# A change to a kernel

A Trainium2 kernel in Tile for eight cores. Each change is traced through the code before it is run; then its result is given, and at the end why.

## The inputs

From the reference program:

~~~python
kernel_name = 'mk_adaln_d1_jaxref_r4_ee35c0'
~~~

The reference program's inputs, by name, type and shape, before any split over the cores:

~~~text
L0_attn_x: bfloat16 [2, 2048, 256]
L0_attn_Wq: bfloat16 [256, 1024]
L0_attn_Wk: bfloat16 [256, 1024]
L0_attn_Wv: bfloat16 [256, 1024]
L0_attn_Wo: bfloat16 [1024, 256]
L0_ffn_g1: bfloat16 [256]
L0_ffn_g2: bfloat16 [256]
L0_ffn_Wq: bfloat16 [256, 256]
L0_ffn_Wkc: bfloat16 [64, 256]
L0_ffn_Wvc: bfloat16 [64, 256]
L0_ffn_Wo: bfloat16 [256, 256]
L0_ffn_Wr: bfloat16 [8, 256]
L0_ffn_expert_bias: bfloat16 [8]
L0_ffn_sW1: bfloat16 [256, 256]
L0_ffn_sW2: bfloat16 [256, 256]
L0_ffn_sW3: bfloat16 [256, 256]
L0_ffn_eW1: bfloat16 [8, 256, 256]
L0_ffn_eW2: bfloat16 [8, 256, 256]
L0_ffn_eW3: bfloat16 [8, 256, 256]
L0_c: bfloat16 [2, 256]
L0_wmod: bfloat16 [256, 1536]
~~~

## The kernel

This version passes the check below.

~~~python
from contextlib import ExitStack
import numpy as np
import ml_dtypes
import concourse.bass as bass
import concourse.tile as tile
from concourse import mybir
from concourse.libnrt import PhysicalAddress, get_dma_mask_from_physical, logical_to_physical_core_id
from concourse.kernels.custom_comms.mesh import tile_mesh_allgather_device
DT = mybir.dt
F32, BF, F16 = DT.float32, DT.bfloat16, DT.float16
AF = mybir.ActivationFunctionType
ALU = mybir.AluOpType
AX = mybir.AxisListType
GROUPS = [list(range(8))]
SAME = all(
    logical_to_physical_core_id(lg, n, trn_type="TRN2") == logical_to_physical_core_id(lg, n + 2, trn_type="TRN2")
    for lg in range(128)
    for n in range(2)
)
ALL = ("core_a", "core_b", "hbm")
def input_shard_spec():
    return {
        "L0_c": ("core_a", None),
        "L0_ffn_eW1": (ALL, None, None),
        "L0_ffn_eW2": (ALL, None, None),
        "L0_ffn_eW3": (ALL, None, None),
    }
def _tables():
    key = np.arange(128)[:, None]
    qry = np.arange(64)[None, :]
    band = np.where((key >= qry) & (key <= qry + 64), 0.0, -1e30).astype(np.float32)
    bt = np.concatenate([band.T, band.T], 0)
    masks = np.tile(bt[None, :, None, :], (8, 1, 8, 1))
    for r in (0, 4):
        masks[r, :, 0, :64] = -1e30
    return masks.reshape(8 * 128, 1024).astype(ml_dtypes.bfloat16)
def kernel(tc, ins, outs):
    nc = tc.nc
    out = outs[0]
    PS = bass.MemoryType.PSUM
    pid = nc.partition_id()
    masks_d = nc.inline_tensor(_tables(), name="band_masks")
    id_d = nc.inline_tensor(np.eye(128, dtype=np.float32), name="ident_f32")
    idb_d = nc.inline_tensor(np.eye(128).astype(ml_dtypes.bfloat16), name="ident_bf")
    sel_np = np.zeros((8, 8, 128), np.float32)
    for e in range(8):
        sel_np[e, e, :] = 1.0
    sel_d = nc.inline_tensor(sel_np.reshape(8, 1024).astype(ml_dtypes.bfloat16), name="sel_rows")
    with ExitStack() as ctx:
        per = ctx.enter_context(tc.tile_pool(name="per", bufs=1))
        T = lambda name, shape, d: per.tile(shape, d, name=name)
        xf = ins["L0_attn_x"].rearrange("b s d -> (b s) d")
        x_u = T("x_u", [128, 5, 256], BF)
        nc.sync.dma_start(
            out=x_u[:, 1:4, :],
            in_=xf[bass.ds(pid * 512 + 64, 384), :].rearrange("(j p) d -> p j d", p=128),
        )
        nc.sync.dma_start(out=x_u[0:64, 4, :], in_=xf[bass.ds(pid * 512 + 448, 64), :])
        nc.sync.dma_start(out=x_u[0:64, 0, :], in_=xf[bass.ds((pid * 512 + 4032) % 4096, 64), :])
        nc.sync.dma_start(out=x_u[64:128, 0, :], in_=xf[bass.ds(pid * 512, 64), :])
        cT = T("cT", [128, 2], BF)
        nc.scalar.dma_start(out=cT[:], in_=ins["L0_c"].rearrange("o (k p) -> p (o k)", p=128))
        wmod = T("wmod", [128, 2, 1536], BF)
        wm_v = ins["L0_wmod"].rearrange("(k p) n -> p k n", p=128)
        id32 = T("id32", [128, 128], F32)
        nc.scalar.dma_start(out=id32[:], in_=id_d[:, :])
        nc.scalar.dma_start(out=wmod[:, :, 0:512], in_=wm_v[:, :, 0:512])
        wqkv = [T("a" + n, [128, 2, 1024], BF) for n in ("Wq", "Wk", "Wv")]
        for q, n, eng in ((2, "Wv", nc.sync), (0, "Wq", nc.scalar), (1, "Wk", nc.sync)):
            eng.dma_start(out=wqkv[q][:], in_=ins["L0_attn_" + n].rearrange("(k p) n -> p k n", p=128))
        idb = T("idb", [128, 128], BF)
        nc.scalar.dma_start(out=idb[:], in_=idb_d[:, :])
        maskT = T("maskT", [128, 8, 128], BF)
        nc.sync.dma_start(
            out=maskT[:], in_=masks_d[bass.ds(pid * 128, 128), :].rearrange("p (b n) -> p b n", b=8)
        )
        eraw = T("eraw", [128, 3, 2, 256], BF)
        for m, n in enumerate(("eW1", "eW3", "eW2")):
            nc.sync.dma_start(
                out=eraw[:, m], in_=ins["L0_ffn_" + n].rearrange("e (k p) n -> p (e k) n", p=128)
            )
        sraw = T("sraw", [128, 5, 2, 256], BF)
        for m, n in enumerate(("sW1", "sW3", "sW2", "Wq", "Wo")):
            nc.sync.dma_start(
                out=sraw[:, m], in_=ins["L0_ffn_" + n].rearrange("(k p) n -> p k n", p=128)
            )
        aWo = T("aWo", [128, 8, 256], BF)
        nc.sync.dma_start(out=aWo[:], in_=ins["L0_attn_Wo"].rearrange("(k p) n -> p k n", p=128))
        x_t = T("x_t", [128, 4, 256], BF)
        nc.sync.dma_start(
            out=x_t[:], in_=xf[bass.ds(pid * 512, 512), :].rearrange("(j p) d -> p j d", p=128)
        )
        nc.sync.dma_start(out=wmod[:, :, 512:1536], in_=wm_v[:, :, 512:1536])
        kvraw = T("kvraw", [128, 256], BF)
        nc.sync.dma_start(out=kvraw[0:64, :], in_=ins["L0_ffn_Wkc"][:, :])
        nc.sync.dma_start(out=kvraw[64:128, :], in_=ins["L0_ffn_Wvc"][:, :])
        wr_raw = T("wr_raw", [8, 256], BF)
        nc.sync.dma_start(out=wr_raw[:], in_=ins["L0_ffn_Wr"][:, :])
        g12 = T("g12", [128, 2, 2], BF)
        nc.sync.dma_start(out=g12[:, 0, :], in_=ins["L0_ffn_g1"].rearrange("(k p) -> p k", p=128))
        nc.sync.dma_start(out=g12[:, 1, :], in_=ins["L0_ffn_g2"].rearrange("(k p) -> p k", p=128))
        ebias = T("ebias", [128, 8], BF)
        nc.sync.dma_start(
            out=ebias[:], in_=ins["L0_ffn_expert_bias"].rearrange("(o e) -> o e", o=1).to_broadcast([128, 8])
        )
        selr = T("selr", [8, 8, 128], BF)
        nc.sync.dma_start(out=selr[:], in_=sel_d.rearrange("p (e q) -> p e q", e=8))
        ewT = T("ewT", [128, 8, 1536], BF)
        swT = T("swT", [128, 5, 2, 256], BF)
        wkT = T("wkT", [128, 2, 128], BF)
        wvT = T("wvT", [128, 2, 64], BF)
        wrT = T("wrT", [128, 2, 8], BF)
        g32 = T("g32", [128, 2, 2], F32)
        modB = T("modB", [128, 4, 256], F32)
        modC = T("modC", [128, 4], F32)
        x1 = T("x1", [128, 4, 256], F32)
        X = T("X", [128, 4, 256], F32)
        oT_hi = T("oT_hi", [128, 8, 512], BF)
        oT_lo = T("oT_lo", [128, 8, 512], BF)
        shift2 = T("shift2", [128, 1], F32)
        nc.vector.memset(shift2[:], -48.0)
        nhalf = T("nhalf", [128, 8], F32)
        nc.vector.memset(nhalf[:], -0.5)
        npre = T("npre", [128, 8], F32)
        nc.gpsimd.tensor_tensor(npre[:, 0:1], nhalf[:, 0:1], nhalf[:, 0:1], ALU.mult)
        eye2 = T("eye2", [128, 64], BF)
        ones = T("ones", [128, 1], F32)
        nc.vector.memset(ones[:], 1.0)
        FIVE = [mybir.EngineType.PE, mybir.EngineType.Activation, mybir.EngineType.DVE, mybir.EngineType.Pool, mybir.EngineType.SP]
        def in_range(den, n, bank):
            ok = T(f"ok{n}", [128, n], F32)
            nc.vector.tensor_scalar(ok[:], den, 1e-25, None, ALU.is_ge)
            nc.vector.scalar_tensor_tensor(ok[:], den, 1e30, ok[:], ALU.is_le, ALU.mult)
            tot = T(f"tot{n}", [128, 1], F32)
            nc.vector.reduce_sum(tot[:], ok[:], axis=AX.X)
            pf = bank([1, 1], F32)
            nc.tensor.matmul(pf[:], tot[:], ones[:], start=True, stop=True)
            cnt = T(f"cnt{n}", [1, 1], DT.int32)
            nc.vector.tensor_scalar(cnt[:], pf[:], 128.0 * n - 0.5, None, ALU.is_le)
            return cnt
        def rsqrt(o, var, eps, w):
            n = var.shape[-1]
            l = w.tile([128, 8], F32, name="lnv")
            nc.vector.tensor_scalar_add(l[:, 0:n], var, eps)
            nc.gpsimd.tensor_tensor(o, l[:, 0:n], nhalf[:, 0:n], ALU.pow)
        kv_mine = T("kv_mine", [128, 1284], BF)
        kv_rest = T("kv_rest", [128, 3, 1284], BF)
        fence = T("fence", [128, 1], F32)
        nc.vector.memset(fence[:], 0.0)
        v16 = kv_mine[:, 1024:1284].bitcast(F16).rearrange("p (j d) -> p j d", d=65)
        def kv_exchange():
            with tc.collective(replica_groups=GROUPS, shared_outs=[kv_rest[:], fence[:]], sems=2) as cc:
                arrived, passed = cc.sems
                met = cc.remote_sem_update_broadcast(passed).ins
                for arm in tc.SwitchCoreId([mybir.EngineType.Pool], n=256 if SAME else 512):
                    rank = arm.logical % 8
                    mine = logical_to_physical_core_id(arm.logical, arm.node_id_4, trn_type="TRN2")
                    free = 0xFFFF
                    for d in (1, 2, 3):
                        mate = (rank // 4) * 4 + (rank + d) % 4
                        ph = logical_to_physical_core_id(arm.logical - rank + mate, arm.node_id_4, trn_type="TRN2")
                        ok = get_dma_mask_from_physical(mine, ph) & free
                        use = sum(1 << e for e in [e for e in range(16) if ok >> e & 1][:5])
                        assert bin(use).count("1") == 5
                        free &= ~use
                        pa = PhysicalAddress.from_phys(ph)
                        cc.remote_dma(
                            kv_rest[:, 3 - d, :], kv_mine[:], remote_sem=arrived, pid=pa.pnc, routing_id=pa.rid,
                            dma_engine_mask=use,
                        )
                cc.wait_inc(arrived, 15, acquire=[kv_rest[:]])
                cc.wait_inc(passed, met.remote_sem_inc(), acquire=[fence[:]])
        ENG = {mybir.EngineType.PE, mybir.EngineType.Activation, mybir.EngineType.DVE}
        with (
            tc.tile_pool(name="w1", bufs=2) as wk,
            tc.tile_pool(name="pA", bufs=1, space=PS) as pp,
        ):
            two = lambda t: pp.tile([128, 2, 512], F32, name=t)
            one = lambda t: pp.tile([128, 512], F32, name=t)
            with tc.tile_pool(name="a1", bufs=1) as a1, tc.manual_schedule(engines=ENG):
                warm = wk.tile([128, 1], F32, name="warm")
                nc.scalar.activation(warm[:], shift2[:], AF.Exp)
                st = wk.tile([128, 5, 6], F32, name="st")
                mv = wk.tile([128, 5, 2], F32, name="mv")
                nc.vector.memset(mv[:], 1.0)
                for j in (1, 2, 3, 4, 0):
                    n = 128 if j < 4 else 64
                    nc.vector.bn_stats(st[0:n, j, :], x_u[0:n, j, :])
                    nc.vector.bn_aggr(mv[0:n, j, :], st[0:n, j, :])
                rs = wk.tile([128, 5], F32, name="rs")
                rsqrt(rs[:], mv[:, :, 1], 1e-5, wk)
                c32 = wk.tile([128, 2], F32, name="c32")
                nc.vector.tensor_copy(c32[:], cT[:])
                s32 = wk.tile([128, 2], F32, name="s32")
                nc.scalar.activation(s32[:], c32[:], AF.Exp, scale=-1.0)
                nc.vector.tensor_scalar_add(s32[:], s32[:], 1.0)
                nc.vector.reciprocal(s32[:], s32[:])
                nc.vector.tensor_mul(s32[:], s32[:], c32[:])
                s3 = wk.tile([128, 2, 3], BF, name="s3")
                for i in range(3):
                    nc.vector.tensor_copy(s3[:, :, i], s32[:])
                    if i < 2:
                        nc.vector.tensor_sub(s32[:], s32[:], s3[:, :, i])
                sB = a1.tile([128, 2, 3, 128], BF, name="sB")
                nc.gpsimd.tensor_copy(sB[:], s3[:].unsqueeze(3).to_broadcast([128, 2, 3, 128]))
                pc = one("tr")
                for q in range(4):
                    for k in range(2):
                        nc.tensor.matmul(
                            pc[:, 4 * q : 4 * q + 3], wmod[:, k, q * 128 : q * 128 + 128], s3[:, k, :],
                            start=(k == 0), stop=(k == 1),
                        )
                xn = a1.tile([128, 5, 256], F32, name="xn")
                h32 = xn[:].rearrange("p a b -> p (a b)")[:, 0:1152].rearrange("p (k n) -> p k n", k=2)
                h_hi = a1.tile([128, 2, 576], BF, name="h_hi")
                h_lo = a1.tile([128, 2, 576], BF, name="h_lo")
                hp = [two("A"), two("B")]
                for j in range(5):
                    n = 128 if j < 4 else 64
                    nc.vector.tensor_scalar(
                        xn[0:n, j, :], x_u[0:n, j, :], mv[0:n, j, 0:1], rs[0:n, j : j + 1], ALU.subtract, ALU.mult
                    )
                    for k in range(2):
                        dst = hp[k][:, 0, j * 128 : j * 128 + 128] if j < 4 else hp[k][:, 1, 0:64]
                        nc.tensor.transpose(dst, xn[0:n, j, k * 128 : k * 128 + 128], id32[0:n, 0:n])
                pcv = pc[:, 0:16].rearrange("p (q t) -> p q t", t=4)[:, :, 0:3]
                nc.vector.reduce_sum(modC[:], pcv, axis=AX.X)
                nc.vector.tensor_scalar_add(modC[:, 2:4], modC[:, 2:4], 1.0)
                for k in range(2):
                    flat = hp[k][:].rearrange("p a b -> p (a b)")[:, 0:576]
                    nc.scalar.activation(
                        h32[:, k, :], flat, AF.Identity, scale=modC[:, 2 + k : 3 + k], bias=modC[:, k : k + 1]
                    )
                    nc.vector.tensor_copy(h_hi[:, k, :], h32[:, k, :])
                    nc.vector.tensor_sub(h_lo[:, k, :], h32[:, k, :], h_hi[:, k, :])
                nc.gpsimd.memset(v16[:, :, 64:65], 1.0)
                v_hi = a1.tile([128, 5, 16, 65], BF, name="v_hi")
                v_lo = a1.tile([128, 5, 16, 64], BF, name="v_lo")
                vo_hi = a1.tile([128, 4, 16, 65], BF, name="vo_hi")
                vo_lo = a1.tile([128, 4, 16, 64], BF, name="vo_lo")
                nc.gpsimd.memset(v_hi[:, :, :, 64:65], 1.0)
                for j in range(5):
                    n = 128 if j < 4 else 64
                    pv = two("CAB"[j % 3])
                    for half in range(2):
                        i = 0
                        for hh in (h_hi, h_lo):
                            for k in range(2):
                                nc.tensor.matmul(
                                    pv[0:n, half, :], hh[:, k, j * 128 : j * 128 + n],
                                    wqkv[2][:, k, half * 512 : half * 512 + 512], start=(i == 0), stop=(i == 3),
                                )
                                i += 1
                    src = pv[0:n].rearrange("p a (h d) -> p (a h) d", d=64)
                    nc.scalar.copy(v_hi[0:n, j, :, 0:64], src)
                    nc.vector.tensor_sub(v_lo[0:n, j], src, v_hi[0:n, j, :, 0:64])
                for j in range(4):
                    nc.sync.dma_start(out=vo_hi[0:64, j], in_=v_hi[64:128, j])
                    nc.sync.dma_start(out=vo_hi[64:128, j], in_=v_hi[0:64, j + 1])
                    nc.sync.dma_start(out=vo_lo[0:64, j], in_=v_lo[64:128, j])
                    nc.sync.dma_start(out=vo_lo[64:128, j], in_=v_lo[0:64, j + 1])
                nc.gpsimd.tensor_copy(g32[:], g12[:])
                ew_mine = a1.tile([128, 3, 2, 256], BF, name="ew_mine")
                def transpose_w(dst, src):
                    pt = pp.tile([128, 2, 256], BF, name="tr")
                    for a in range(2):
                        for b in range(2):
                            nc.tensor.transpose(
                                pt[:, b, a * 128 : a * 128 + 128], src[:, a, b * 128 : b * 128 + 128], idb[:]
                            )
                    nc.vector.tensor_copy(dst, pt[:])
                def transpose_small():
                    pt = pp.tile([128, 2, 256], BF, name="tr")
                    for b in range(2):
                        nc.tensor.transpose(pt[:, b, 0:128], kvraw[:, b * 128 : b * 128 + 128], idb[:])
                        nc.tensor.transpose(pt[:, b, 128:136], wr_raw[:, b * 128 : b * 128 + 128], idb[0:8, 0:8])
                    nc.vector.tensor_copy(wkT[:, :, 0:64], pt[:, :, 0:64])
                    nc.vector.tensor_copy(wkT[:, :, 64:128], pt[:, :, 0:64])
                    nc.vector.tensor_copy(wvT[:], pt[:, :, 64:128])
                    nc.vector.tensor_copy(wrT[:], pt[:, :, 128:136])
                nc.gpsimd.tensor_copy(eye2[0:64, :], idb[0:64, 0:64])
                nc.gpsimd.tensor_copy(eye2[64:128, :], idb[64:128, 64:128])
                fill = [lambda m=m: transpose_w(ew_mine[:, m], eraw[:, m]) for m in range(3)]
                fill += [lambda m=m: transpose_w(swT[:, m], sraw[:, m]) for m in range(5)] + [transpose_small]
                Q, K, PT, OT = {}, {}, {}, {}
                def proj(p):
                    cs = slice(p * 128, p * 128 + 128)
                    pq = one("pq")
                    i = 0
                    for hh in (h_hi, h_lo):
                        for k in range(2):
                            nc.tensor.matmul(pq[:], wqkv[0][:, k, cs], hh[:, k, 64:576], start=(i == 0), stop=(i == 3))
                            i += 1
                    pk = two("A")
                    for half in range(2):
                        i = 0
                        for hh in (h_hi, h_lo):
                            for k in range(2):
                                nc.tensor.matmul(
                                    pk[:, half, 0:288], wqkv[1][:, k, cs], hh[:, k, half * 288 : half * 288 + 288],
                                    start=(i == 0), stop=(i == 3),
                                )
                                i += 1
                    q_hi = wk.tile([128, 512], BF, name="q_hi")
                    q_lo = wk.tile([128, 512], BF, name="q_lo")
                    nc.scalar.copy(q_hi[:], pq[:])
                    nc.vector.tensor_sub(q_lo[:], pq[:], q_hi[:])
                    k_hi = wk.tile([128, 576], BF, name="k_hi")
                    k_lo = wk.tile([128, 576], BF, name="k_lo")
                    kh2 = lambda t: t[:].rearrange("p (a b) -> p a b", a=2)
                    nc.scalar.copy(kh2(k_hi), pk[:, :, 0:288])
                    nc.vector.tensor_sub(kh2(k_lo), pk[:, :, 0:288], kh2(k_hi))
                    Q[p], K[p] = (q_hi, q_lo), (k_hi, k_lo)
                def scores(p):
                    (q_hi, q_lo), (k_hi, k_lo) = Q[p], K[p]
                    S = two("B")
                    for b in range(8):
                        bs = slice(b * 64, b * 64 + 64)
                        ks = slice(b * 64, b * 64 + 128)
                        for ti in range(4):
                            for a in range(2):
                                r = slice(64 * a, 64 * a + 64)
                                lhs, rhs = (
                                    (maskT[r, b, :], eye2[r, :]),
                                    (k_hi[r, ks], q_hi[r, bs]),
                                    (k_hi[r, ks], q_lo[r, bs]),
                                    (k_lo[r, ks], q_hi[r, bs]),
                                )[ti]
                                nc.tensor.matmul(
                                    S[:, a, bs], lhs, rhs, start=(ti == 0), stop=(ti == 3), skip_group_check=True
                                )
                    P = wk.tile([128, 2, 512], F32, name="P")
                    nc.scalar.activation(P[:], S[:], AF.Exp, scale=0.125)
                    P_hi = P[:].rearrange("p a b -> p (a b)").bitcast(BF).rearrange("p (a b t) -> p a b t", a=2, t=2)[:, :, :, 1]
                    P_lo = wk.tile([128, 2, 512], BF, name="P_lo")
                    nc.gpsimd.tensor_sub(P_lo[:], P[:], P_hi)
                    PT[p] = (P_hi, P_lo)
                def av(p):
                    P_hi, P_lo = PT[p]
                    O = two("C")
                    for a in range(2):
                        h = 2 * p + a
                        for b2 in range(4):
                            for ti in range(3):
                                for par in range(2):
                                    b = 2 * b2 + par
                                    vh = (vo_hi if par else v_hi)[:, b2, h, :]
                                    vl = (vo_lo if par else v_lo)[:, b2, h, :]
                                    r = slice(64 * par, 64 * par + 64)
                                    bs = slice(b * 64, b * 64 + 64)
                                    lhs, rhs = ((P_hi, vh), (P_hi, vl), (P_lo, vh))[ti]
                                    w = 64 if ti == 1 else 65
                                    nc.tensor.matmul(
                                        O[r, a, b2 * 65 : b2 * 65 + w], lhs[:, a, bs], rhs,
                                        start=(ti == 0), stop=(ti == 2), skip_group_check=True,
                                    )
                    Ov = O[:, :, 0:260].rearrange("p a (i d) -> p a i d", d=65)
                    rd = wk.tile([128, 2, 4, 1], F32, name="rd")
                    nc.vector.reciprocal(rd[:], Ov[:, :, :, 64:65])
                    o32 = wk.tile([128, 4, 2, 64], F32, name="o32")
                    for a in range(2):
                        nc.vector.tensor_mul(
                            o32[:, :, a, :], Ov[:, a, :, 0:64], rd[:, a].to_broadcast([128, 4, 64])
                        )
                    OT[p] = o32
                def otr(p):
                    pt2 = one("tr")
                    for i in range(4):
                        nc.tensor.transpose(
                            pt2[:, i * 128 : i * 128 + 128], OT[p][:, i].rearrange("p a d -> p (a d)"), id32[:]
                        )
                    nc.scalar.copy(oT_hi[:, p, :], pt2[:])
                    nc.vector.tensor_sub(oT_lo[:, p, :], pt2[:], oT_hi[:, p, :])
                for it in range(11):
                    if it < 8:
                        proj(it)
                    if it < len(fill):
                        fill[it]()
                    if 0 <= it - 1 < 8:
                        scores(it - 1)
                    if 0 <= it - 2 < 8:
                        av(it - 2)
                    if 0 <= it - 3 < 8:
                        otr(it - 3)
                    if it == 8:
                        pm = two("A")
                        for half in range(2):
                            i = 0
                            for k in range(2):
                                for t in range(3):
                                    nc.tensor.matmul(
                                        pm[:, half, :], sB[:, k, t, :],
                                        wmod[:, k, 512 + half * 512 : 1024 + half * 512],
                                        start=(i == 0), stop=(i == 5),
                                    )
                                    i += 1
                        nc.scalar.copy(modB[:], pm[:].rearrange("p a (s d) -> p (a s) d", d=256))
                        nc.vector.tensor_scalar_add(modB[:, 2, :], modB[:, 2, :], 1.0)
                        for s in (0, 3):
                            sg = wk.tile([128, 256], F32, name="sg")
                            nc.vector.tensor_scalar(sg[:], modB[:, s, :], 0.0, 2.0, ALU.is_ge, ALU.mult)
                            nc.scalar.activation(modB[:, s, :], modB[:, s, :], AF.Abs)
                            nc.vector.tensor_scalar(modB[:, s, :], modB[:, s, :], 0.25, None, ALU.max)
                            nc.vector.scalar_tensor_tensor(
                                modB[:, s, :], sg[:], -1.0, modB[:, s, :], ALU.add, ALU.mult
                            )
                    if it == 2:
                        tile_mesh_allgather_device(
                            tc, ewT[:], ew_mine[:].rearrange("p m k n -> p (m k n)"), "R p f -> S p R f",
                            replica_groups=GROUPS,
                        )
            with tc.tile_pool(name="a2", bufs=1) as a1, tc.manual_schedule(engines=ENG):
                mv2 = a1.tile([128, 4, 2], F32, name="mv2")
                st2 = a1.tile([128, 4, 6], F32, name="st2")
                ms = a1.tile([128, 4], F32, name="ms")
                rs2 = a1.tile([128, 4], F32, name="rs2")
                rs3 = a1.tile([128, 4], F32, name="rs3")
                n_hi = a1.tile([128, 2, 512], BF, name="n_hi")
                n_lo = a1.tile([128, 2, 512], BF, name="n_lo")
                np_ = [one("pq"), one("tr")]
                xr = [a1.tile([128, 256], F32, name=f"xr{i}") for i in range(4)]
                def ln_a(i):
                    px = two("ABCA"[i])
                    n = 0
                    for p in range(8):
                        for oo in (oT_hi, oT_lo):
                            nc.tensor.matmul(
                                px[:, 0, 0:256], oo[:, p, i * 128 : i * 128 + 128], aWo[:, p, :],
                                start=(n == 0), stop=(n == 15),
                            )
                            n += 1
                    nc.vector.tensor_mul(x1[:, i, :], px[:, 0, 0:256], modB[:, 0, :])
                    nc.vector.tensor_add(x1[:, i, :], x1[:, i, :], x_t[:, i, :])
                    nc.vector.bn_stats(st2[:, i, :], x1[:, i, :])
                    nc.vector.bn_aggr(mv2[:, i, :], st2[:, i, :])
                    rsqrt(rs2[:, i : i + 1], mv2[:, i, 1:2], 1e-5, wk)
                def ln_b(i):
                    t = wk.tile([128, 256], F32, name="lt")
                    nc.vector.scalar_tensor_tensor(
                        t[:], x1[:, i, :], mv2[:, i, 0:1], modB[:, 2, :], ALU.subtract, ALU.mult
                    )
                    nc.vector.scalar_tensor_tensor(
                        X[:, i, :], t[:], rs2[:, i : i + 1], modB[:, 1, :], ALU.mult, ALU.add
                    )
                    junk = wk.tile([128, 256], F32, name="junk")
                    nc.scalar.activation(
                        junk[:], X[:, i, :], AF.Square, scale=1.0 / 16.0, accum_out=ms[:, i : i + 1]
                    )
                def ln_c(i):
                    rsqrt(rs3[:, i : i + 1], ms[:, i : i + 1], 1e-6, wk)
                def ln_d(i):
                    nc.vector.tensor_scalar(xr[i][:], X[:, i, :], rs3[:, i : i + 1], None, ALU.mult)
                    for k in range(2):
                        nc.tensor.transpose(
                            np_[k][:, i * 128 : i * 128 + 128], xr[i][:, k * 128 : k * 128 + 128], id32[:]
                        )
                for i in range(8):
                    if i < 4:
                        ln_a(i)
                    if 0 <= i - 1 < 4:
                        ln_b(i - 1)
                    if 0 <= i - 2 < 4:
                        ln_c(i - 2)
                    if 0 <= i - 3 < 4:
                        ln_d(i - 3)
                for k in range(2):
                    nc.scalar.activation(n_hi[:, k, :], np_[k][:], AF.Copy, scale=g32[:, 0, k : k + 1])
                    nc.vector.scalar_tensor_tensor(
                        n_lo[:, k, :], np_[k][:], g32[:, 0, k : k + 1], n_hi[:, k, :], ALU.mult, ALU.subtract
                    )
                def proj2(dst, w, cols):
                    i = 0
                    for hh in (n_hi, n_lo):
                        for k in range(2):
                            nc.tensor.matmul(dst, w[:, k, cols], hh[:, k, :], start=(i == 0), stop=(i == 3))
                            i += 1
                pk2 = two("B")
                proj2(pk2[:, 0, :], wkT, slice(0, 128))
                pv2 = two("C")
                for j in range(4):
                    i = 0
                    for hh in (n_hi, n_lo):
                        for k in range(2):
                            nc.tensor.matmul(
                                pv2[:, 0, j * 64 : j * 64 + 64], hh[:, k, j * 128 : j * 128 + 128], wvT[:, k, :],
                                start=(i == 0), stop=(i == 3),
                            )
                            i += 1
                nc.scalar.copy(kv_mine[:, 0:512], pk2[:, 0, :])
                nc.vector.tensor_sub(kv_mine[:, 512:1024], pk2[:, 0, :], kv_mine[:, 0:512])
                nc.scalar.copy(v16[:, :, 0:64], pv2[:, 0, 0:256].rearrange("p (j d) -> p j d", d=64))
                kv_exchange()
                q2_hi = T("q2_hi", [128, 2, 512], BF)
                q2_lo = T("q2_lo", [128, 2, 512], BF)
                for m in range(2):
                    pq2 = two("AB"[m])
                    proj2(pq2[:, 0, :], swT[:, 3], slice(m * 128, m * 128 + 128))
                    nc.scalar.copy(q2_hi[:, m, :], pq2[:, 0, :])
                    nc.vector.tensor_sub(q2_lo[:, m, :], pq2[:, 0, :], q2_hi[:, m, :])
        late = ctx.enter_context(tc.tile_pool(name="late", bufs=1))
        L_ = lambda name, shape, d: late.tile(shape, d, name=name)
        o2 = L_("o2", [128, 2, 4, 128], F16)
        X2 = L_("X2", [128, 4, 256], F32)
        R = L_("R", [128, 4, 256], F32)
        xfT = L_("xfT", [128, 2, 512], F16)
        xfl = L_("xfl", [128, 2, 512], F16)
        combT = L_("combT", [8, 512], BF)
        id16 = L_("id16", [128, 128], F16)
        efull = L_("efull", [128, 16], F32)
        nc.gpsimd.tensor_copy(id16[:], idb[:])
        nc.gpsimd.memset(efull[:], float(np.e))
        res = [L_(f"res{h}", [128, 512], BF) for h in range(2)]
        gat = [L_(f"gat{h}", [128, 8, 512], BF) for h in range(2)]
        den2 = L_("den2", [128, 2, 8], F32)
        KV = [kv_mine[:, :]] + [kv_rest[:, d, :] for d in range(3)]
        of = out.rearrange("b s d -> (b s) d").rearrange("(r i p) d -> p r i d", i=4, p=128)
        with (
            tc.tile_pool(name="w2", bufs=4) as wk,
            tc.tile_pool(name="wg", bufs=1) as wg,
            tc.tile_pool(name="pg", bufs=2, space=PS) as pg,
        ):
            gl = lambda shape, d: pg.tile(shape, d, name="gl")
            def glue(h):
                hs = slice(h * 256, h * 256 + 256)
                hi = slice(2 * h, 2 * h + 2)
                g = {}
                t = lambda name, shape, d=F32: wg.tile(shape, d, name=name)
                def s0():
                    pt = gl([128, 2, 2, 128], F16)
                    for i in range(2):
                        for k in range(2):
                            nc.tensor.transpose(pt[:, i, k, :], o2[:, k, 2 * h + i, :], id16[:])
                    g["oT"] = t("oT", [128, 2, 2, 128], F16)
                    nc.vector.tensor_copy(g["oT"][:], pt[:])
                def s1():
                    px = gl([128, 2, 256], F32)
                    for i in range(2):
                        for k in range(2):
                            nc.tensor.matmul(
                                px[:, i, :], g["oT"][:, i, k, :], swT[:, 4, k, :], start=(k == 0), stop=(k == 1)
                            )
                    nc.vector.tensor_add(X2[:, hi, :], px[:], X[:, hi, :])
                    ms = t("ms", [128, 2])
                    for i in range(2):
                        junk = t("junk", [128, 256])
                        nc.scalar.activation(
                            junk[:], X2[:, 2 * h + i, :], AF.Square, scale=1.0 / 16.0, accum_out=ms[:, i : i + 1]
                        )
                    nc.gpsimd.tensor_mul(R[:, hi, :], X2[:, hi, :], modB[:, 3:4, :].to_broadcast([128, 2, 256]))
                    nc.gpsimd.tensor_add(R[:, hi, :], R[:, hi, :], x1[:, hi, :])
                    g["ms"] = ms
                def s1b():
                    g["rs"] = t("rs", [128, 2])
                    rsqrt(g["rs"][:], g["ms"][:], 1e-6, wg)
                def s1c():
                    xr = t("xr", [128, 2, 256])
                    for i in range(2):
                        nc.vector.tensor_scalar(
                            xr[:, i, :], X2[:, 2 * h + i, :], g["rs"][:, i : i + 1], None, ALU.mult
                        )
                    g["xr"] = xr
                def s2():
                    pn = gl([128, 2, 256], F32)
                    for i in range(2):
                        for k in range(2):
                            nc.tensor.transpose(
                                pn[:, k, i * 128 : i * 128 + 128], g["xr"][:, i, k * 128 : k * 128 + 128], id32[:]
                            )
                    for k in range(2):
                        gk = g32[:, 1, k : k + 1]
                        nc.vector.tensor_scalar(xfT[:, k, hs], pn[:, k, :], gk, None, ALU.mult)
                        nc.vector.scalar_tensor_tensor(
                            xfl[:, k, hs], pn[:, k, :], gk, xfT[:, k, hs], ALU.mult, ALU.subtract
                        )
                def s3():
                    lg = gl([128, 2, 8], F32)
                    for i in range(2):
                        n = 0
                        for xx in (xfT, xfl):
                            for k in range(2):
                                c = h * 256 + i * 128
                                nc.tensor.matmul(
                                    lg[:, i, :], xx[:, k, c : c + 128], wrT[:, k, :], start=(n == 0), stop=(n == 3)
                                )
                                n += 1
                    L = t("L", [128, 2, 8])
                    nc.vector.tensor_add(L[:], lg[:], ebias[:].unsqueeze(1).to_broadcast([128, 2, 8]))
                    mx = t("mx", [128, 2, 1])
                    nc.vector.reduce_max(mx[:], L[:], axis=AX.X)
                    nc.vector.tensor_sub(L[:], L[:], mx[:].to_broadcast([128, 2, 8]))
                    Le = t("Le", [128, 2, 8])
                    nc.gpsimd.tensor_tensor(
                        Le[:], efull[:].rearrange("p (a b) -> p a b", a=2), L[:], ALU.pow
                    )
                    g["L"] = Le
                def s3b():
                    L = g["L"]
                    sm = t("sm", [128, 2, 1])
                    nc.vector.reduce_sum(sm[:], L[:], axis=AX.X)
                    nc.vector.reciprocal(sm[:], sm[:])
                    nc.vector.tensor_mul(L[:], L[:], sm[:].to_broadcast([128, 2, 8]))
                    t8 = t("t8", [128, 2, 8])
                    for i in range(2):
                        nc.vector.max(t8[:, i, :], L[:, i, :])
                    dw = t("dw", [128, 2, 1])
                    nc.vector.tensor_sub(dw[:], t8[:, :, 0:1], t8[:, :, 1:2])
                    w2_ = t("w2_", [128, 2, 1])
                    nc.gpsimd.tensor_tensor(w2_[:], efull[:, 0:2].unsqueeze(2), dw[:], ALU.pow)
                    g["t8"], g["w2"], g["dw"] = t8, w2_, dw
                def s3c():
                    L, t8, w2_, dw = g["L"], g["t8"], g["w2"], g["dw"]
                    bc = lambda v: v.to_broadcast([128, 2, 8])
                    comb = t("comb", [128, 2, 8])
                    nc.vector.tensor_scalar_add(w2_[:], w2_[:], 1.0)
                    nc.vector.reciprocal(w2_[:], w2_[:])
                    nc.vector.tensor_scalar(dw[:], w2_[:], -2.0, 1.0, ALU.mult, ALU.add)
                    nc.vector.tensor_tensor(comb[:], L[:], bc(t8[:, :, 0:1]), ALU.is_equal)
                    nc.vector.tensor_mul(comb[:], comb[:], bc(dw[:]))
                    nc.vector.tensor_add(comb[:], comb[:], bc(w2_[:]))
                    nc.vector.tensor_tensor(L[:], L[:], bc(t8[:, :, 1:2]), ALU.is_ge)
                    nc.vector.tensor_mul(comb[:], comb[:], L[:])
                    g["comb"] = comb
                def s4():
                    pct = gl([8, 256], F32)
                    for i in range(2):
                        nc.tensor.transpose(pct[:, i * 128 : i * 128 + 128], g["comb"][:, i, :], id32[:])
                    nc.vector.tensor_copy(combT[:, hs], pct[:])
                return dict(s0=s0, s1=s1, s1b=s1b, s1c=s1c, s2=s2, s3=s3, s3b=s3b, s3c=s3c, s4=s4)
            G0, G1 = glue(0), glue(1)
            with (
                tc.tile_pool(name="ps2", bufs=2, space=PS) as pb,
                tc.tile_pool(name="po2", bufs=1, space=PS) as po,
                tc.manual_schedule(engines=ENG),
            ):
                plan0 = {2: ("s0",), 4: ("s1",), 6: ("s1b", "s1c"), 8: ("s2",), 10: ("s3",), 12: ("s3b",), 14: ("s3c",), 16: ("s4",)}
                for h in range(2):
                    hs = slice(h * 256, h * 256 + 256)
                    O2 = po.tile([128, 2, 512], F32, name="O2")
                    Ps = {}
                    def sc2(kt):
                        src = KV[kt // 4]
                        kc = (kt % 4) * 128
                        S = pb.tile([128, 2, 2, 256], F32, name="S2")
                        for m in range(2):
                            for ti, (ko, qq) in enumerate(((0, q2_hi), (0, q2_lo), (512, q2_hi))):
                                for a in range(2):
                                    r = slice(64 * a, 64 * a + 64)
                                    nc.tensor.matmul(
                                        S[:, a, m, :], src[r, ko + kc : ko + kc + 128], qq[r, m, hs],
                                        start=(ti == 0), stop=(ti == 2),
                                    )
                        P = wk.tile([128, 2, 2, 256], BF, name="P2")
                        nc.scalar.activation(P[:], S[:], AF.Exp, scale=0.125, bias=shift2[:, 0:1])
                        Ps[kt] = P
                    def av2(kt):
                        P = Ps[kt]
                        vv = KV[kt // 4][:, 1024:1284].bitcast(F16)[:, (kt % 4) * 65 : (kt % 4) * 65 + 65]
                        for a in range(2):
                            for m in range(2):
                                for i in range(2):
                                    n = 2 * m + i
                                    nc.tensor.matmul(
                                        O2[:, a, n * 65 : n * 65 + 65], P[:, a, m, i * 128 : i * 128 + 128], vv,
                                        start=(kt == 0 and n == 0), stop=(kt == 15), skip_group_check=True,
                                    )
                    for kt in range(0, 18, 2):
                        for j in (kt, kt + 1):
                            if j < 16:
                                sc2(j)
                        for j in (kt - 2, kt - 1):
                            if j >= 0:
                                av2(j)
                        if h == 1:
                            for name in plan0.get(kt, ()):
                                G0[name]()
                    Ov = O2[:, :, 0:260].rearrange("p a (m i d) -> p a m i d", i=2, d=65)
                    rd = wk.tile([128, 2, 2, 2], F32, name="rd2")
                    nc.vector.reciprocal(rd[:], Ov[:, :, :, :, 64])
                    nc.vector.tensor_copy(den2[:, h].rearrange("p (a m i) -> p a m i", a=2, m=2), Ov[:, :, :, :, 64])
                    o2v = o2[:, :, 2 * h : 2 * h + 2, :].rearrange("p m i (a d) -> p a m i d", a=2)
                    for a in range(2):
                        for m in range(2):
                            nc.vector.tensor_mul(
                                o2v[:, a, m], Ov[:, a, m, :, 0:64], rd[:, a, m].unsqueeze(2).to_broadcast([128, 2, 64])
                            )
            with (
                tc.tile_pool(name="ph", bufs=2, space=PS) as ph,
                tc.tile_pool(name="py", bufs=2, space=PS) as py,
                tc.manual_schedule(engines=ENG),
            ):
                order = [8] + list(range(8))
                gs, cbs = {}, {}
                Ys = [py.tile([128, 2, 256], F32, name="Y") for _ in range(2)]
                def weights(e):
                    if e == 8:
                        return swT[:, 0], swT[:, 1], swT[:, 2]
                    v = ewT[:, e, :].rearrange("p (m k n) -> p m k n", m=3, k=2)
                    return v[:, 0], v[:, 1], v[:, 2]
                def combine(h, e):
                    cb = gl([128, 2, 256], F32)
                    for j in range(2):
                        nc.tensor.matmul(
                            cb[:, j, :], selr[:, e + j, :], combT[:, h * 256 : h * 256 + 256], start=True, stop=True
                        )
                    if (h, e) not in cbs:
                        cbs[h, e] = cbs[h, e + 1] = wk.tile([128, 2, 256], BF, name="cbs")
                    nc.scalar.copy(cbs[h, e][:], cb[:])
                def hidden(h, e):
                    W1, W3, _ = weights(e)
                    hh = ph.tile([128, 2, 2, 256], F32, name="hh")
                    for w, W in enumerate((W1, W3)):
                        for f in range(2):
                            for k in range(2):
                                nc.tensor.matmul(
                                    hh[:, w, f, :], W[:, k, f * 128 : f * 128 + 128],
                                    xfT[:, k, h * 256 : h * 256 + 256], start=(k == 0), stop=(k == 1),
                                )
                    sl = wk.tile([128, 2, 256], BF, name="sl")
                    nc.scalar.activation(sl[:], hh[:, 0], AF.Silu)
                    if e != 8:
                        nc.vector.tensor_mul(sl[:], sl[:], cbs[h, e][:, e % 2 : e % 2 + 1, :].to_broadcast([128, 2, 256]))
                    if (h, e) not in gs:
                        gs[h, e] = wk.tile([128, 2, 256], BF, name="gg")
                    nc.vector.tensor_mul(gs[h, e][:], hh[:, 1], sl[:])
                def down(h, e):
                    W2 = weights(e)[2]
                    gg = gs[h, e]
                    for i in range(2):
                        for k in range(2):
                            nc.tensor.matmul(
                                Ys[h][:, i, :], gg[:, k, i * 128 : i * 128 + 128], W2[:, k, :],
                                start=(e == 8 and k == 0 and i == 0), stop=(e == 7 and k == 1),
                                skip_group_check=True,
                            )
                def finish(h):
                    ff = wk.tile([128, 2, 256], F32, name="ff")
                    rv = res[h][:].rearrange("p (i d) -> p i d", d=256)
                    nc.vector.tensor_mul(ff[:], Ys[h][:], modB[:, 3:4, :].to_broadcast([128, 2, 256]))
                    nc.vector.tensor_add(rv, ff[:], R[:, 2 * h : 2 * h + 2, :])
                def send(h):
                    tile_mesh_allgather_device(tc, gat[h][:], res[h][:], "R p f -> S p R f", replica_groups=GROUPS)
                    for q in range(2):
                        for r in range(4 * q, 4 * q + 4):
                            nc.sync.dma_start(
                                out=of[:, r, 2 * h : 2 * h + 2],
                                in_=gat[h][:, r, :].rearrange("p (i d) -> p i d", d=256),
                            )
                def experts(h, n):
                    if n % 2 == 1 and n < 8:
                        combine(h, n - 1)
                    if n < 9:
                        hidden(h, order[n])
                    if n:
                        down(h, order[n - 1])
                def exact_attention2():
                    q2h, q2l = (t[:].rearrange("p m n -> p (m n)") for t in (q2_hi, q2_lo))
                    o2f = o2[:].rearrange("p m i d -> p (m i d)")
                    with tc.For_i(0, 1024, 128) as c:
                        qc = wg.tile([128, 2, 128], BF, name="eq")
                        nc.vector.tensor_copy(qc[:, 0, :], q2h[:, bass.ds(c, 128)])
                        nc.vector.tensor_copy(qc[:, 1, :], q2l[:, bass.ds(c, 128)])
                        for a in range(2):
                            r = slice(64 * a, 64 * a + 64)
                            SS = [ph.tile([128, 2, 2, 256], F32, name="hh") for _ in range(2)]
                            mx = wg.tile([128, 2], F32, name="emx")
                            for z in range(2):
                                for y in range(2):
                                    src = KV[2 * z + y]
                                    for ti, (qq, ko) in enumerate(((0, 0), (0, 512), (1, 0))):
                                        nc.tensor.matmul(
                                            SS[z][:, y], qc[r, qq, :], src[r, ko : ko + 512],
                                            start=(ti == 0), stop=(ti == 2),
                                        )
                                nc.vector.reduce_max(
                                    mx[:, z : z + 1], SS[z][:].rearrange("p a b c -> p (a b c)"), axis=AX.X
                                )
                            nm = wg.tile([128, 1], F32, name="enm")
                            nc.vector.tensor_max(nm[:], mx[:, 0:1], mx[:, 1:2])
                            nc.vector.tensor_scalar(nm[:], nm[:], -0.125, None, ALU.mult)
                            P = wg.tile([128, 2, 1024], BF, name="eP")
                            PT_ = wg.tile([128, 16, 128], BF, name="ePT")
                            for z in range(2):
                                nc.scalar.activation(
                                    P[:, z, :], SS[z][:].rearrange("p a b c -> p (a b c)"), AF.Exp, scale=0.125,
                                    bias=nm[:, 0:1],
                                )
                                pt = gl([128, 8, 128], BF)
                                for y in range(8):
                                    nc.tensor.transpose(pt[:, y, :], P[:, z, y * 128 : y * 128 + 128], idb[:])
                                nc.vector.tensor_copy(PT_[:, 8 * z : 8 * z + 8, :], pt[:])
                            O = gl([128, 65], F32)
                            for kt in range(16):
                                vv = KV[kt // 4][:, 1024:1284].bitcast(F16)[:, (kt % 4) * 65 : (kt % 4) * 65 + 65]
                                nc.tensor.matmul(O[:], PT_[:, kt, :], vv, start=(kt == 0), stop=(kt == 15))
                            rd = wg.tile([128, 1], F32, name="erd")
                            nc.vector.reciprocal(rd[:], O[:, 64:65])
                            nc.vector.tensor_scalar(
                                o2f[:, bass.ds(c + 64 * a, 64)], O[:, 0:64], rd[:, 0:1], None, ALU.mult
                            )
                bad2 = in_range(den2[:].rearrange("p a b -> p (a b)"), 16, gl)
                redo2 = nc.values_load(bad2[0:1, 0:1], engines=FIVE, min_val=0, max_val=1)
                plan1 = {3: ("s0",), 4: ("s1",), 5: ("s1b",), 6: ("s1c", "s2"), 7: ("s3",), 8: ("s3b",), 9: ("s3c",)}
                for n in range(10):
                    if n == 3:
                        with tc.If(redo2 > 0):
                            exact_attention2()
                            for step in G0.values():
                                step()
                            for j in range(3):
                                experts(0, j)
                    experts(0, n)
                    for name in plan1.get(n, ()):
                        G1[name]()
                finish(0)
                send(0)
                for n in range(10):
                    experts(1, n)
                    if n == 0:
                        G1["s4"]()
                finish(1)
                send(1)
~~~

## The check

Each version is built for the chip and then run in the instruction-level simulator with its race detector on. The run must end, and the outputs must be finite and agree with the reference within bounds. A version can fail by a data race, a semaphore race, a deadlock, NaN or inf, wrong values, a read of memory that it has not written, or a refusal by the build. The simulator fills memory that was never written with NaN and refuses most reads of bytes that still belong to an earlier tile. Tile gives a tile its slot at its first write; tiles of one tag take their slots in the order in which the code first writes them, while other ready work may be reordered; a deadlock over slots is found when the kernel is built.

## Change 1, to the kernel above

~~~diff
--- before.py
+++ after.py
@@ -799,23 +799,23 @@
                             )
                 bad2 = in_range(den2[:].rearrange("p a b -> p (a b)"), 16, gl)
                 redo2 = nc.values_load(bad2[0:1, 0:1], engines=FIVE, min_val=0, max_val=1)
-                plan1 = {3: ("s0",), 4: ("s1",), 5: ("s1b",), 6: ("s1c", "s2"), 7: ("s3",), 8: ("s3b",), 9: ("s3c",)}
+                plan1 = {0: ("s0",), 1: ("s1",), 2: ("s1b",), 3: ("s1c", "s2"), 4: ("s3",), 6: ("s3b",), 7: ("s3c",), 8: ("s4",)}
                 for n in range(10):
-                    if n == 3:
-                        with tc.If(redo2 > 0):
-                            exact_attention2()
-                            for step in G0.values():
-                                step()
-                            for j in range(3):
-                                experts(0, j)
                     experts(0, n)
                     for name in plan1.get(n, ()):
                         G1[name]()
+                with tc.If(redo2 > 0):
+                    exact_attention2()
+                    for G in (G0, G1):
+                        for step in G.values():
+                            step()
+                    gs.clear()
+                    cbs.clear()
+                    for n in range(10):
+                        experts(0, n)
                 finish(0)
                 send(0)
                 for n in range(10):
                     experts(1, n)
-                    if n == 0:
-                        G1["s4"]()
                 finish(1)
                 send(1)
~~~

### Trace

1. Hunk, in order.
 - `plan1` is renumbered: G1's s0 to s3c run at n=0..7 rather than 3..9, and `s4` moves from `experts(1, 0)` to n=8. This touches tag `gl` (PSUM), the `wg` tags, and the h=1 halves of X2, R, xfT, xfl and combT.
 - The `tc.If` leaves n==3 and follows the loop. Its body now reruns G0 and G1, clears `gs` and `cbs`, and repeats all ten `experts(0, n)`. This touches tags `gg`, `cbs`, `sl`, `hh`, `gl`, and the bank of `Ys[0]`.
 - `G1["s4"]()` is dropped from the h=1 loop.

2. Is the input of G1's s0 ready at n=0? It reads `o2[:, k, 2 * h + i, :]` for h=1, that is, indices 2 and 3. Those are written by `nc.vector.tensor_mul(o2v[:, a, m], ...)` at the end of the h=1 attention trip, before this scope opens in program order. Tile makes PE wait for DVE. No writer lies between, since `exact_attention2` now comes later.

3. Chain of G1 by trips.
 - n=0: s0 writes `g["oT"]`.
 - n=1: s1 reads it and writes X2 and R for `hi`=2:4, and `ms`.
 - n=2: s1b writes `rs`.
 - n=3: s1c writes `xr`, then s2 writes xfT and xfl columns 256:512.
 - n=4: s3 reads those columns and writes `g["L"]`.
 - n=6: s3b writes t8, w2, dw.
 - n=7: s3c writes comb.
 - n=8: s4 writes combT[:, 256:512].
 
 Every dictionary entry exists in Python before it is read. The Pool steps (`rsqrt`, `pow`) are tracked through their tiles.

4. Does the early s4 disturb `combine(0, e)`? That call reads `combT[:, 0:256]` at n=1, 3, 5, 7; s4 at n=8 writes columns 256:512. The ranges are disjoint and the reads are emitted earlier. The first h=1 reader is `combine(1, 0)` at n=1 of the second loop, because `if n % 2 == 1 and n < 8` excludes n=0. So dropping s4 there leaves no unwritten read.

5. Slot cycle on `gl` (two slots) under manual order? At n=1 the PE sequence is combine(0,0) into one slot, hidden(0,0), down(0,8), then s1's `px`. The combine slot is freed by `nc.scalar.copy(cbs[h, e][:], cb[:])`, issued before hidden's Silu. The previous s0 slot is freed by a DVE copy issued at n=0. At n=3 three gl tiles appear: combine(0,2), with s2's `pn` after it, and at n=4 `lg`. Each is drained by an ACT or DVE instruction emitted before the next gl tile of that slot. Each consumer depends only on earlier work, so no cycle forms. `hh` keeps its two slots of 4096 bytes: 4 banks, with gl 2 and Y 2, total 8.

6. The `wg` tags have one slot each. G0's tiles were last read at kt=16 of the attention trip, so G1's at n=0 onward find them released. At the `If`, is a G1 tile still awaiting a read after it? Its last tile, comb, is read by s4 at n=8. Nothing of G1 outlives the loop, so G0's rerun inside the branch can take every slot. G0 ends with its own s4 before G1 starts again, so the two never hold a tag at once.

7. The `values_load` still stands before the loop, after `in_range`. `redo2` is only compared later, at a place where all five engines hold the register. `in_range` releases its `pf` gl tile by the DVE compare into `cnt`. Nothing rewrites `bad2`.

8. Body of the branch, experts. Clearing `gs` makes each `hidden(0, e)` create a fresh `gg`; does a tile made only in the branch get read after it? In the branch n=0 writes gs[0,8], n=1 writes gs[0,0] and down reads gs[0,8], and n=9 only reads gs[0,7]. All nine are read inside. With four slots at most two are live at once. `cbs` pairs: combine(0,0) serves experts 0 and 1, and combine(0,6) serves 6 and 7, all inside. The later h=1 loop uses keys (1, e), which were never in either dictionary. So skipping the branch leaves no unwritten tile for a later reader.

9. Is `Ys[0]` correct whether or not the branch runs? Without it, the first loop completes: e=8 starts, e=7 stops. With it, the e=8, k=0, i=0 matmul has `start` again. The Trainium skill's PSUM page states that such a matmul clears the written bits of the whole 2 KiB bank over the quadrants written. Y is 2 × 256 × 4 = 2048 bytes on 128 partitions, so the i=1 half has its bits cleared too and its first matmul overwrites. The second full sum replaces the first rather than adding. `finish(0)` reads after either path.

10. Does the rerun of glue find intact inputs? s1 computes `X2 = px + X` and `R = X2*modB + x1`; X, x1 and modB are not altered. xfT and combT are overwritten before the repeated experts read them. The repeat of G1 matters now, because its first pass used the old o2; the loop `for G in (G0, G1)` covers it, so h=1 also sees the corrected values.

11. PSUM inside `exact_attention2`: two `hh` tiles per `a`, plus gl `pt` and `O`. At the end of the first loop all hh tiles have been read by hidden(0,7)'s multiply. The slots come free before the branch. `Ys[0]` holds its own bank and is untouched by it. `Ys[1]` is first written in the h=1 loop, after the branch.

12. Space: no new tag or shape appears; `gg`, `cbs` and `sl` keep [128, 2, 256] BF at four slots. No operand changes engine or memory.

13. Collectives: `send(0)` still follows `finish(0)`, outside the branch, so cores that branch differently still meet. No wait of the exchange was removed.

14. Weighing: no fault was found. The riskiest new access is the branch-local `gg` and `cbs` tiles with the repeated sum into `Ys[0]`; it is closed by `gs.clear()`, by reads wholly inside the branch, and by `start=(e == 8 and k == 0 and i == 0)`. What remains is the builder's treatment of a longer conditional body, on which the printed lines show no obstacle. The forecast is a pass.

Verdict before the run: it passes the check (chance of passing: 87 in 100).

### Result

The version passed the check.

## Why change 1 passed

A near version deadlocked:

~~~text
concourse.bass_interp.DeadlockException: Deadlock detected!
Tile gg_3652 (needed by I-3653, InstTensorTensor from kernel.py::724) is waiting for a slot of tag 'gg' (without tag= or offset=, a tile's tag is its name) of pool 'w2' (bufs=4); all of that tag's slots are held by gg_3538, gg_3564, gg_3595, gg_3622.
If the tiles on a line above must be live at the same time, raise bufs= for their tag or give some of them another tag.
Core 0, ins I-3668, InstTensorTensor from kernel.py::587 deadlocked waiting for instruction I-3653, InstTensorTensor from kernel.py::724 to start in instruction I-3668
[cut]
~~~

From that version to this one:

~~~diff
--- before.py
+++ after.py
@@ -810,4 +810,6 @@
                         for step in G.values():
                             step()
+                    gs.clear()
+                    cbs.clear()
                     for n in range(10):
                         experts(0, n)
~~~

The easiest place to break is the life of the `gg` tiles. `hidden` makes one only under `if (h, e) not in gs`, and pool `w2` gives the tag four slots. The first loop makes nine, for `order` 8, 0 to 7, at n=0..8.

The near version differs only by lacking `gs.clear()` and `cbs.clear()`. There the branch's `experts(0, n)` finds every key present and writes the old tiles again, so each tile's last use lies after the first loop. The tiles for experts 8, 0, 1 and 2 then keep all four slots. The fifth, for expert 3 at n=4, cannot get one. The message says this: `gg_3652` waits while four `gg` tiles hold the tag. I-3668 is likely an operation of G1's s3, planned at n=4 and queued on DVE behind that multiply.

With `gs.clear()` the branch makes fresh tiles, and each first-loop tile ends at its `down`. `cbs` alone would have fitted: four pair tiles, four slots (not run).

The kernel before change 1 repeated only n=0..2, so it reused three tiles, within four slots; its `experts(0, 3)` needed tile (0, 1) after the join. Now all nine are read inside the branch. The rule, last use frees the slot, comes from code and message.

On a chip. No chip run of this version is shown, and a pass in the simulator leaves that open.

The trace in hindsight. Step 8 decided it: fresh `gg` tiles in the branch, each read there, so none crosses the join. It did not say that the uncleared dictionary would stretch nine first-loop tiles over four slots, which is the failure the clear prevents.

Step 5 is false at "At n=3 three gl tiles appear": two do, combine(0,2) and `pn`; `lg` comes at n=4. The conclusion does not depend on it.

The build's acceptance settles the slot-cycle doubts of steps 5, 6 and 11. It does not show that the `tc.If` body was executed, so the repeated sum of step 9 rests on the code and the skill page.

To carry over. When a conditional repeats a loop whose tiles are cached in a dictionary, count the tiles that the repeat would reuse against `bufs`. If the cache is cleared instead, check that every fresh tile is read inside the branch and none after the join.
